# A change to a kernel

A Trainium2 kernel in raw Bass. Each change is traced through the code before it is run; then its result is given, and at the end why.

## The kernel

This version passes the check below. Parts that the changes do not touch are left out, as marked.

~~~python
# ... lines 1 to 7 stand in the diff
    u32 = mybir.dt.uint32
    i32 = mybir.dt.int32
    ALU = mybir.AluOpType
    ACT = mybir.ActivationFunctionType
    AX = mybir.AxisListType.X
    ds = bass.ds
    P = 128
    B, S, D = x.shape
    M = ctx_tokens.shape[1]
    HD = Wv.shape[1]
    DH = 64
    H = HD // DH
    E, _, F = w1.shape
    TOP = 2
    NT = B * S // P
    TB = S // P
    KD = D // P
    NP = HD // P
    NF = F // P
    HM = H * M
    CH = 512
    NCH = S // CH
    BANK = 512
    NQ = B * TOP
    SCALE = DH ** -0.5
    EPS = 1e-5
    LEAD, LAG = 2, 3
# ... lines 35 to 37 left out
    cursor = [(nc.sbuf_base + 63) // 64 * 64]
    def place(name, shape, dtype=f32, at=None):
        size = 4
        for n in shape[1:]:
            size *= n
        offset = cursor[0] if at is None else at[0]
        t = nc.alloc_sbuf_tensor_at(name, shape, dtype, offset=offset)
        (cursor if at is None else at)[0] = offset + (size + 31) // 32 * 32
        return t
    xt = place("xt", [P, NT, D])
    ident = place("ident", [P, P])
# ... lines 49 to 55 stand in the diff
    ve_p = place("ve_p", [P, TB])
    nu_p = place("nu_p", [P, TB])
    ve_x = place("ve_x", [P, NT])
    ve_y = place("ve_y", [P, NT])
    dm = place("dm", [P, TB])
    nu = place("nu", [P, TB])
    gg = place("gg", [1, 2])
# ... lines 63 to 68 stand in the diff
    rep = place("rep", [P, KD])
    repb = place("repb", [P, KD, P])
    lg = place("lg", [P, E])
# ... lines 72 to 92 left out
    cursor[0] = (cursor[0] + 63) // 64 * 64
    first = [cursor[0]]
    wk_sb = place("wk_sb", [P, KD, HD], at=first)
    wv_sb = place("wv_sb", [P, KD, HD], at=first)
    wo_sb = place("wo_sb", [P, NP, D], at=first)
    wqT = place("wqT", [P, NP, D], at=first)
    kT_sb = place("kT_sb", [P, NP, B, M], at=first)
# ... lines 100 to 105 stand in the diff
    w1_hi = [place("w1_hi_0", [P, KD, F], f32r, at=first2)]
    w1_lo = [place("w1_lo_0", [P, KD, F], f32r, at=first2)]
    w2_hi = [place("w2_hi_0", [P, NF, D], f32r, at=first2)]
    w2_lo = [place("w2_lo_0", [P, NF, D], f32r, at=first2)]
# ... lines 110 to 115 stand in the diff
    a_hi = place("a_hi", [P, KD, B * HM], f32r, at=second)
    a_lo = place("a_lo", [P, KD, B * HM], f32r, at=second)
    vw = place("vw", [P, B * NP, 2 * D], f32r, at=second)
    sx_home = [second[0]]
    sx = place("sx", [P, 2, HM], at=second)
# ... lines 121 to 129 stand in the diff
    stage_w2.append(place("stage_w2_1", [P, NF, D], at=second2))
    w1_hi.append(place("w1_hi_1", [P, KD, F], f32r, at=second2))
    w1_lo.append(place("w1_lo_1", [P, KD, F], f32r, at=second2))
    w2_hi.append(place("w2_hi_1", [P, NF, D], f32r, at=second2))
# ... lines 134 to 138 left out
    def as_f32(ap):
        return ap.bitcast(f32)
    stack = ExitStack()
    with stack:
        ps = stack.enter_context(nc.psum_tensor("ps", [P, 8, BANK], f32))
        def sem(name):
            return stack.enter_context(nc.semaphore(name))
        ld_ctx, ld_wo = (sem("ld_" + n) for n in ("ctx", "wo"))
# ... lines 147 to 153 stand in the diff
        tile_done, tile_ready = sem("tile_done"), sem("tile_ready")
        ident_ready, zeros_ready, rows_ready = sem("ident_ready"), sem("zeros_ready"), sem("rows_ready")
        warm_ready, guess_ready = sem("warm_ready"), sem("guess_ready")
        bias_done = sem("bias_done")
        tanh_done, tg_spread, tg_ready = sem("tanh_done"), sem("tg_spread"), sem("tg_ready")
        grp_done, grp_act, grp_dve = sem("grp_done"), sem("grp_act"), sem("grp_dve")
# ... lines 160 to 167 stand in the diff
        pT_done, phi_ready, plo_ready, out_done, x1_done = (
            sem(n) for n in ("pT_done", "phi_ready", "plo_ready", "out_done", "x1_done"))
        y_ready, yT_done, yhi_ready, ylo_ready = (
# ... lines 171 to 177 stand in the diff
        w_hi_done, w_lo_done = sem("w_hi_done"), sem("w_lo_done")
        h_done, gelu_done, hhi_ready, hlo_ready, w2_done = (
            sem(n) for n in ("h_done", "gelu_done", "hhi_ready", "hlo_ready", "w2_done"))
# ... lines 181 to 185 left out
        LOGITS = [2, 7]
# ... lines 187 to 206 left out
        T_END = NT - CH // P
# ... lines 208 to 228 left out
        oT0_ready, oT1_ready, oTT_done, x2_done, stored = (
            sem(n) for n in ("oT0_ready", "oT1_ready", "oTT_done", "x2_done", "stored"))
        A0, V0 = [("A", i) for i in range(8)], [("vT", 0), ("vT", 1)] + [("VW", i) for i in range(4)]
        LATE = {5: ("VW", 4), 7: ("VW", 6)}
        late_groups = [(kind, i + odd) for kind, i in LATE.values() for odd in range(2)]
# ... lines 234 to 240 stand in the diff
        ACT_READS = [("kT", 0), ("kT", 1), ("vT", 0)]
        reader = {}
        counts = {"act": 0, "dve": 0}
        for kind, i in groups:
# ... lines 245 to 248 left out
        def a_part(w, i):
            half, ct, odd = i // 4, i // 2 % 2, i % 2
            return w[:, ct, :].rearrange("p (b u m x) -> p u m b x", b=B, u=4, x=M)[:, 2 * half + odd, :, :, :]
        def wait_group_read(eng, kind, i):
            who, n = reader[(kind, i)]
            eng.wait_ge(grp_act if who == "act" else grp_dve, n)
        STEPS = list(range(-LEAD, NT + LAG))
        Y_WITH_X = {8: 0, 9: 1, 10: 2, 11: 3, 12: 4, 13: 6}
        Y_AFTER = {12: 5, 13: 7}
# ... lines 258 to 264 stand in the diff
        def active(t):
            return 0 <= t < NT
        def wait_pos(eng, s, v):
            if v > 0:
                eng.wait_ge(s, v)
        block = stack.enter_context(nc.Block())
        @block.sync
        def _(sp):
# ... lines 273 to 291 stand in the diff
            sp.dma_start(b2_rows[:, :], b2[:, :]).then_inc(ld_b2, 16)
            sp.wait_ge(grp_done, len(groups))
            for q in range(NQ):
                b, slot = q // TOP, q % TOP
                if q < TOP:
                    sp.wait_ge(*((x1_done, 1) if slot == 0 else (scores_done, NT)))
# ... lines 298 to 303 stand in the diff
                    for half in range(2):
                        cols = slice(half * F // 2, (half + 1) * F // 2)
                        sp.dma_start(stage_w1[slot][:, :, cols], w1_e[:, :, cols]).then_inc(staged_half[half], 16)
                else:
                    sp.dma_start(stage_w1[slot][:, :, :], w1_e).then_inc(staged_w1[slot], 16)
                sp.dma_start(stage_w2[slot][:, :, :],
                             w2[ds(e, 1), :, :].rearrange("o (k p) n -> p (o k) n", p=P)).then_inc(staged_w2[slot], 16)
            for i in range(T_END // 2):
                b, t = i * 2 // TB, i * 2 % TB
                sp.wait_ge(x2_done, i + 1)
# ... lines 314 to 319 left out
        def _(pool):
            nc.gpsimd.memset(ident[:, :], 0.0).then_inc(zeros_ready, 1)
            pool.wait_ge(zeros_ready, 1)
            nc.gpsimd.affine_select(out=ident[:, :], in_=ident[:, :], compare_op=ALU.not_equal, fill=1.0,
                                    base=0, pattern=[[-1, P]], channel_multiplier=1).then_inc(ident_ready, 1)
            nc.gpsimd.memset(ones_row[:, :], 1.0).then_inc(rows_ready, 1)
            for e in range(E):
                last = nc.gpsimd.memset(iota[:, e:e + 1], float(e))
# ... lines 328 to 333 left out
            def newton(t0, t1, rstd, var, guess):
                r, n = rstd[:, t0:t1], t1 - t0
                v, u = ve_p[:, 0:n], nu_p[:, 0:n]
                tt, ts = nc.gpsimd.tensor_tensor, nc.gpsimd.tensor_scalar
                pool.wait_ge(guess_ready, guess)
                link(ts(v, var[:, t0:t1], -0.5, None, ALU.mult))
                for _ in range(3):
                    link(tt(u, v, r, ALU.mult))
                    link(tt(u, u, r, ALU.mult))
                    link(ts(u, u, 1.5, None, ALU.add))
                    link(tt(r, u, r, ALU.mult))
            def y_rstds(i):
                newton(*Y_PARTS[i], rstd2, ve_y, len(X_PARTS) + i + 1)
                pool.sem_inc(y_rstd, 1)
# ... lines 348 to 362 stand in the diff
                    pool.wait_ge(recip_done, t + 1)
                    for half in range(2):
                        hs = slice(half * H // 2, (half + 1) * H // 2)
# ... lines 366 to 377 stand in the diff
                if t == Y_PARTS[3][0]:
                    pool.wait_ge(guess_ready, len(X_PARTS) + 4)
# ... lines 380 to 386 stand in the diff
        def _(act):
            act.dma_start(wk_sb[:, :, 0:HD // 2], Wk.rearrange("(k p) n -> p k n", p=P)[:, :, 0:HD // 2]).then_inc(ld_wk[0], 16)
            act.dma_start(gg[:, 0:1], g_xattn.rearrange("(o n) -> o n", o=1)).then_inc(ld_g, 16)
            act.dma_start(gg[:, 1:2], g_ffn.rearrange("(o n) -> o n", o=1)).then_inc(ld_g, 16)
            def y_high(t, bank, c0, until):
                act.wait_ge(yT_done, until)
                for k in range(KD):
                    last = nc.scalar.activation(yT_hi[:, k, t * P:(t + 1) * P],
# ... lines 395 to 404 left out
            def w2_high(half):
# ... lines 406 to 408 left out
                nc.scalar.activation(w2_hi[0][:, rows, :], stage_w2[0][:, rows, :], ACT.Copy,
                                     scale=swt[:, 0:1]).then_inc(w_hi_done, 1)
# ... lines 411 to 414 left out
            def group(kind, i):
                n = number[(kind, i)]
                bank = ps[:, GRP_BANK[(kind, i)], :]
                if kind in ("kT", "vT"):
                    act.wait_ge(grp_done, n + 1)
                    dst = kT_sb if kind == "kT" else vT_sb
                    nc.scalar.activation(dst[:, 4 * i:4 * i + 4, :, :].rearrange("p m b j -> p (m b j)"), bank, ACT.Copy,
                                         scale=SCALE if kind == "kT" else 1.0).then_inc(grp_act, 1)
                if kind == "A":
                    act.wait_ge(grp_done, n + 1)
                    nc.scalar.activation(a_part(a_hi, i), bank.rearrange("p (m b x) -> p m b x", m=4, b=B),
                                         ACT.Copy).then_inc(grp_hi, 1)
                if kind == "VW":
                    if i % 4 == 0:
                        act.wait_ge(bias_done, i // 4 + 1)
                    else:
                        act.wait_ge(grp_done, n + 1)
                    act.wait_ge(tg_ready, 1)
# ... lines 433 to 463 stand in the diff
                t = s - 2
                if active(t):
                    for half in range(2):
# ... lines 467 to 469 left out
                        nc.scalar.activation(pT_hi[:, par, 4 * half:4 * half + 4, :],
                                             ps[:, 4 + half, :].rearrange("p (m i) -> p m i", m=4),
                                             ACT.Copy).then_inc(phi_ready, 1)
                if s == 2:
                    heads(1)
                t = s - 1
                if active(t) and t >= 2:
                    exp_half(t)
# ... lines 478 to 484 stand in the diff
                    group(*V0[5])
                for y in (Y_WITH_X.get(s), Y_AFTER.get(s)):
                    if y is not None:
# ... lines 488 to 503 left out
            def finish(b, c):
                sum_is_through(act, b, c)
                nc.scalar.activation(oT[:, 0, c * CH:(c + 1) * CH], ps[:, 2 * c, :], ACT.Identity,
                                     bias=b2sel[:, b, 0:1]).then_inc(oT0_ready, 1)
# ... lines 508 to 521 left out
            for q in range(NQ):
# ... lines 523 to 528 left out
                def chunk(c):
                    for f in range(NF):
# ... lines 531 to 534 left out
                        nc.scalar.activation(gel[:, f % 4, :], ps[:, h_bank, :], ACT.Gelu,
                                             bias=b1sel[:, b, slot, f:f + 1]).then_inc(gelu_done, 1)
# ... lines 537 to 554 left out
        def _(dve):
            ln = [0]
            def link(ins):
                ln[0] += 1
                ins.then_inc(ln_step, 1)
                dve.wait_ge(ln_step, ln[0])
# ... lines 561 to 574 stand in the diff
                    link(ts(r.bitcast(i32), v.bitcast(i32), -0.5, float(0x5F3759DF), ALU.mult, ALU.add))
                for part in (1, 2, 3):
                    if part in parts:
                        link(stt(u, v, -0.5, r, ALU.mult, ALU.mult))
                        link(tt(u, u, r, ALU.mult))
                        link(stt(r, u, 1.5, r, ALU.add, ALU.mult))
            stats_at = [0]
            stats_of = {}
            def x_stats(i, tiles):
                dve.wait_ge(ld_x[i], 16)
                for t in tiles:
                    nc.vector.bn_stats(stats1[:, t, :], xt[:, t, :]).then_inc(stats_done, 1)
                    stats_at[0] += 1
                    stats_of[t] = stats_at[0]
# ... lines 589 to 595 stand in the diff
                bank = ps[:, GRP_BANK[(kind, i)], :]
                if kind == "ctxT":
                    dve.wait_ge(grp_done, n + 1)
                    nc.vector.tensor_copy(ctxT[:, :, :], bank[:, 0:D].rearrange("p (k i) -> p k i", k=KD)).then_inc(grp_dve, 1)
                if kind == "vT":
                    dve.wait_ge(grp_done, n + 1)
                    nc.vector.tensor_copy(vT_sb[:, 4 * i:4 * i + 4, :, :].rearrange("p m b j -> p (m b j)"),
                                          bank).then_inc(grp_dve, 1)
                if kind == "A":
                    dve.wait_ge(grp_hi, HI_AT[(kind, i)])
                    nc.vector.tensor_tensor(a_part(a_lo, i), bank.rearrange("p (m b x) -> p m b x", m=4, b=B),
                                            as_f32(a_part(a_hi, i)), ALU.subtract).then_inc(grp_dve, 1)
                if kind == "VW":
                    dve.wait_ge(tg_ready, 1)
                    dve.wait_ge(grp_hi, HI_AT[(kind, i)])
                    nc.vector.scalar_tensor_tensor(vw[:, 2 * i:2 * i + 2, D:2 * D],
                                                   bank.rearrange("p (m n) -> p m n", m=2), tg[:, 0:1],
                                                   as_f32(vw[:, 2 * i:2 * i + 2, 0:D]), ALU.mult,
                                                   ALU.subtract).then_inc(grp_dve, 1)
            def out_bias(b):
                dve.wait_ge(ld_bo, 16)
# ... lines 617 to 643 stand in the diff
                    if s != NT + 1:
                        residual_stats(s - LAG)
                if s == 4:
# ... lines 647 to 662 left out
                if active(t):
                    q = (par - 1) % 2
                    dve.wait_ge(exp_done, t + 1)
                    nc.vector.tensor_reduce(sm[:, q, 0:H // 2], sx[:, q, 0:BANK].rearrange("p (h m) -> p h m", m=M),
                                            AX, ALU.add).then_inc(sum_done, 1)
                    dve.wait_ge(sum_done, t + 1)
# ... lines 669 to 691 stand in the diff
                if active(t):
# ... lines 693 to 698 stand in the diff
                if active(t):
                    dve.wait_ge(max_done, t + 1)
                    wait_pos(dve, pT_done, 2 * (t - 1))
                    nc.vector.tensor_tensor(sx[:, par, 0:BANK].rearrange("p (h m) -> p h m", m=M),
                                            sc[:, 0:H // 2, :],
                                            mx[:, par, 0:H // 2].unsqueeze(2).broadcast_to([P, H // 2, M]),
                                            ALU.add).then_inc(sub_done, 1)
# ... lines 706 to 711 left out
                if s == 1:
                    group(*V0[5])
                if s in LATE:
# ... lines 715 to 721 stand in the diff
                    if y is not None:
                        y_tile(y)
                if s == ROUTE0 - 1:
# ... lines 725 to 743 left out
            def y_guess(i):
                t0, t1 = Y_PARTS[i]
# ... lines 746 to 894 left out
        def _(pe):
# ... lines 896 to 904 left out
            def group(kind, i):
                bank = ps[:, GRP_BANK[(kind, i)], :]
                if GRP_BEFORE[(kind, i)]:
                    wait_group_read(pe, *GRP_BEFORE[(kind, i)])
                if kind == "ctxT":
                    pe.wait_ge(ident_ready, 1)
                    pe.wait_ge(ld_ctx, 16)
                    for k in range(KD):
                        last = nc.tensor.transpose(bank[:, k * P:(k + 1) * P], ctx_sb[:, k * P:(k + 1) * P], ident[:, :])
                if kind in ("kT", "vT"):
                    w_sb = wk_sb if kind == "kT" else wv_sb
                    pe.wait_ge(ld_wk[i] if kind == "kT" else ld_wv[i], 16)
                    wait_group_read(pe, "ctxT", 0)
                    for m in range(4):
                        for k in range(KD):
                            c0 = (4 * i + m) * P
                            last = mm(bank[:, m * P:(m + 1) * P], w_sb[:, k, c0:c0 + P], ctxT[:, k, :],
                                      start=(k == 0), stop=(k == KD - 1))
                last.then_inc(grp_done, 1)
            def two_banks(kind, i):
                banks = []
                for odd in range(2):
                    banks.append(ps[:, GRP_BANK[(kind, i + odd)], :])
                    if GRP_BEFORE[(kind, i + odd)]:
                        wait_group_read(pe, *GRP_BEFORE[(kind, i + odd)])
                return banks
            def score_pair(i):
# ... lines 932 to 938 stand in the diff
                        last = mm(banks[odd][:, m * P:(m + 1) * P], wqT[r, 4 * half + m, ct * P:(ct + 1) * P],
                                  kT_sb[r, 4 * half + m, :, :].rearrange("p b j -> p (b j)"), start=True, stop=True)
                        if m == 3:
                            last.then_inc(grp_done, 1)
            def value_pair(i):
# ... lines 944 to 947 left out
                for c in range(2):
                    for pos in range(2):
                        m = 4 * half + 2 * c + pos
                        for odd in range(2):
                            r = slice(odd * DH, (odd + 1) * DH)
                            last = mm(banks[odd][pos * M:(pos + 1) * M, c * D:(c + 1) * D], vT_sb[r, m, b, :],
# ... lines 954 to 966 left out
            def step(s, par):
                t = s - 2
                if active(t):
                    if t == 0:
                        wait_group_read(pe, "VW", 1)
                    for half in range(2):
                        pe.wait_ge(mul_done, 2 * t + half + 1)
                        wait_pos(pe, plo_ready, 2 * t + half - 1)
                        for m in range(4):
                            c0 = (4 * half + m) * P
                            last = nc.tensor.transpose(ps[:, 4 + half, m * P:(m + 1) * P],
                                                       sx[:, par, c0:c0 + P], ident[:, :])
                        last.then_inc(pT_done, 1)
                if s in EARLY:
                    pe.wait_ge(sub_done, NT)
                    if s == NT:
                        pe.wait_ge(w1_first, 1)
                    else:
                        pe.wait_ge(w_lo_done, 1)
                    for f in EARLY[s]:
                        if EARLY_BANK[f] == 3:
                            pe.wait_ge(head_done, NT)
                        first_layer(0, 0, f)
# ... lines 990 to 1011 stand in the diff
                if active(t):
                    if t == 1:
                        wait_group_read(pe, "vT", 0)
# ... lines 1015 to 1017 left out
                    if s - 1 in LATE:
                        wait_group_read(pe, LATE[s - 1][0], LATE[s - 1][1] + 1)
                    pe.wait_ge(xlo_ready, t + 1)
                    wait_pos(pe, sub_done, t - 1)
                    wait_pos(pe, head_done, t - 1)
                    if t == ROUTE0 + 1:
                        pe.wait_ge(idx_ready, 1)
                    boff = (t // TB) * HM
                    for c in range(2):
# ... lines 1027 to 1033 stand in the diff
                if s == 0:
                    group("vT", 1)
                    value_pair(0)
                    pe.wait_ge(sub_done, 1)
# ... lines 1038 to 1043 left out
                if active(t):
                    if t % TB == 0:
                        wait_group_read(pe, "VW", 4 * (t // TB) + 3)
                    wait_pos(pe, x1_done, t - 1)
                    bm = (t // TB) * NP
                    acc = ps[:, 6, par * D:(par + 1) * D]
                    for m in range(NP):
# ... lines 1051 to 1057 stand in the diff
                        last = three(acc, pT_hi[:, par, m, :], pT_lo[:, par, m, :], vh, vl, m == 0, m == NP - 1)
                    last.then_inc(out_done, 1)
            def y_transpose(t, bank, c0):
                pe.wait_ge(y_ready, t + 1)
                for k in range(KD):
                    last = nc.tensor.transpose(ps[:, bank, c0 + k * P:c0 + (k + 1) * P],
                                               yb[:, t % 2, k * P:(k + 1) * P], ident[:, :])
                last.then_inc(yT_done, 1)
            def route(b):
# ... lines 1067 to 1069 left out
                for k in range(KD):
                    last = mm(ps[:, LOGITS[b], D:D + E], repb[:, k, :], gate_sb[:, k, :], start=(k == 0), stop=(k == KD - 1))
                last.then_inc(logits_done, 1)
            def first_layer(q, c, f):
                slot, n = q % TOP, (c + q * NCH) * NF + f
                tok = (c + q // TOP * NCH) * CH
                first = q == 0 and c == 0
# ... lines 1077 to 1079 left out
                for k in range(KD):
                    hi, lo = (w[slot][:, k, f * P:(f + 1) * P] for w in (w1_hi, w1_lo))
                    last = three(ps[:, h_bank, :], hi, lo, yT_hi[:, k, ds(tok, CH)], yT_lo[:, k, ds(tok, CH)],
# ... lines 1083 to 1112 left out
            def second_layer(q, c, f):
# ... lines 1114 to 1126 left out
                for d in range(KD):
                    hi, lo = (w[slot][:, f, d * P:(d + 1) * P] for w in (w2_hi, w2_lo))
                    acc = ps[:, ds(c * KD + d, 1), :].rearrange("p o n -> p (o n)")
                    last = three(acc, hi, lo, h_hi[:, f % 4, :], h_lo[:, f % 4, :],
                                 slot == 0 and f == 0, slot == TOP - 1 and f == NF - 1)
                last.then_inc(w2_done, 1)
            def back(pair):
# ... lines 1134 to 1138 left out
                for j in range(2 * KD):
                    t0 = (2 * pair + j // KD) * P % S
                    last = nc.tensor.transpose(ps[:, back_bank(pair), j * P:(j + 1) * P],
# ... lines 1142 to 1184 left out
_INS = ["x", "ctx_1024", "g_xattn", "g_ffn", "L0_xattn_Wq", "L0_xattn_Wk", "L0_xattn_Wv", "L0_xattn_Wo",
        "L0_xattn_bo", "L0_ffn_gate_w", "L0_ffn_w1", "L0_ffn_b1", "L0_ffn_w2", "L0_ffn_b2"]
def _laid_out(a, name):
# ... lines 1188 to 1193 stand in the diff
    import concourse.bacc as _bacc
    from concourse import mybir as _mybir
    from concourse.bass_utils import run_bass_kernel_spmd as _run
    nc = _bacc.Bacc("TRN2", target_bir_lowering=False, num_devices=1)
    arrays, args = {}, []
    for name in _INS:
# ... lines 1200 to 1205 stand in the diff
    gated_cross_attention_moe_kernel(nc, *args, out)
    r = _run(nc, [arrays], core_ids=[0])
    return r.results[0]["out_0_dram"].reshape(shape)
~~~

## The check

Each version is built for the chip and then run in the instruction-level simulator with its race detector on. The run must end, and the outputs must be finite and agree with the reference within bounds. A version can fail by a data race, a semaphore race, a deadlock, NaN or inf, wrong values, a read of memory that it has not written, or a refusal by the build. The simulator fills memory that was never written with NaN and refuses most reads of bytes that still belong to an earlier tile.

## Change 1, to the kernel above

~~~diff
--- before.py
+++ after.py
@@ -1,7 +1,7 @@
 import concourse.bass as bass
 from concourse import mybir
 from contextlib import ExitStack
-def gated_cross_attention_moe_kernel(nc, x, ctx_tokens, g_xattn, g_ffn, Wq, Wk, Wv, Wo, bo,
+def gated_cross_attention_moe_kernel(nc, x, xT, ctx_tokens, g_xattn, g_ffn, Wq, Wk, Wv, Wo, bo,
                                      gate_w, w1, b1, w2, b2, out):
     f32 = mybir.dt.float32
     f32r = mybir.dt.float32r
@@ -49,7 +49,7 @@
     gate_sb = place("gate_sb", [P, KD, E])
     stats1 = place("stats1", [P, NT, 6])
     stats2 = stats1
-    mean1 = place("mean1", [P, NT])
+    wq_off = place("wq_off", [P, NP])
     rstd1 = place("rstd1", [P, NT])
     mean2 = place("mean2", [P, NT])
     rstd2 = place("rstd2", [P, NT])
@@ -63,6 +63,7 @@
     tg_row = place("tg_row", [1, 2])
     tg = place("tg", [P, 2])
     mx = place("mx", [P, 2, H])
+    mxs = place("mxs", [P, 2, H // 2])
     sm = place("sm", [P, 2, H])
     rs = place("rs", [P, 2, H])
     ysum = place("ysum", [P, KD, NT])
@@ -100,6 +101,9 @@
     vT_sb = place("vT_sb", [P, NP, B, M], at=first)
     ctx_sb = place("ctx_sb", [P, D], at=first)
     ctxT = place("ctxT", [P, KD, P], at=first)
+    XS0, XS1 = 6, 14
+    xs = [place("xs0", [P, XS0, KD, P], at=first),
+          place("xs1", [P, XS1 - XS0, KD, P], at=[cursor[0]])]
     first2 = [cursor[0]]
     stage_w1 = [place("stage_w1_0", [P, KD, F], at=first2)]
     stage_w2 = [place("stage_w2_0", [P, NF, D], at=first2)]
@@ -110,6 +114,7 @@
     first3 = [first2[0]]
     oT = place("oT", [P, KD, S], at=first2)
     yb = place("yb", [P, 2, D], at=first3)
+    xs.append(place("xs2", [P, NT - XS1, KD, P], at=first3))
     assert first3[0] <= first2[0]
     second = [max(first[0], first2[0])]
     second2 = [second[0]]
@@ -121,9 +126,9 @@
     third = [second[0]]
     pT_hi = place("pT_hi", [P, 2, NP, P], f32r, at=second)
     pT_lo = place("pT_lo", [P, 2, NP, P], f32r, at=second)
-    xT_hi = place("xT_hi", [P, 2, KD, P], f32r, at=second)
-    xT_lo = place("xT_lo", [P, 2, KD, P], f32r, at=second)
-    xn = place("xn", [P, 2, D], at=second)
+    XB = 3
+    xT_hi = place("xT_hi", [P, XB, KD, P], f32r, at=second)
+    xT_lo = place("xT_lo", [P, XB, KD, P], f32r, at=second)
     yT_hi = place("yT_hi", [P, KD, NT * P], f32r, at=second)
     yT_lo = place("yT_lo", [P, KD, NT * P], f32r, at=second)
     stage_w1.append(place("stage_w1_1", [P, KD, F], at=second2))
@@ -147,7 +152,7 @@
         ld_wv = [sem(f"ld_wv_{i}") for i in range(2)]
         ld_wq = [sem(f"ld_wq_{i}") for i in range(2)]
         ld_wk = [sem(f"ld_wk_{i}") for i in range(2)]
-        ld_x = [sem(f"ld_x_{i}") for i in range(4)]
+        ld_x = [sem(f"ld_x_{i}") for i in range(3)]
         ld_g, ld_bo, ld_gate, ld_b12 = sem("ld_g"), sem("ld_bo"), sem("ld_gate"), sem("ld_b12")
         ld_b2 = sem("ld_b2")
         mixT_done, mixT_ready, b2_done, b2_added = (sem(n) for n in ("mixT_done", "mixT_ready", "b2_done", "b2_added"))
@@ -160,8 +165,10 @@
         grp_hi = sem("grp_hi")
         stats_done, ln_step, pool_step = sem("stats_done"), sem("ln_step"), sem("pool_step")
         ln_ready, xc_ready = sem("ln_ready"), sem("xc_ready")
-        xn_ready, xT_done, xhi_ready, xlo_ready = (
-            sem(n) for n in ("xn_ready", "xT_done", "xhi_ready", "xlo_ready"))
+        xhi_ready, xlo_ready = (sem(n) for n in ("xhi_ready", "xlo_ready"))
+        ld_xT = [sem(f"ld_xT_{i}") for i in range(4)]
+        wq_sum, wq_mean, wq_act, wq_pool = (sem(n) for n in ("wq_sum", "wq_mean", "wq_act", "wq_pool"))
+        mxs_ready = sem("mxs_ready")
         scores_done, head_done, max_done, sub_done, exp_done, sum_done, recip_done, mul_done = (
             sem(n) for n in ("scores_done", "head_done", "max_done", "sub_done", "exp_done", "sum_done",
                              "recip_done", "mul_done"))
@@ -171,7 +178,7 @@
             sem(n) for n in ("y_ready", "yT_done", "yhi_ready", "ylo_ready"))
         rep_ready, logits_done, idx_ready, gap_ready, gap_done, sel_ready = (
             sem(n) for n in ("rep_ready", "logits_done", "idx_ready", "gap_ready", "gap_done", "sel_ready"))
-        y_rstd, x_rstd, xn_by_dve, w1_first = sem("y_rstd"), sem("x_rstd"), sem("xn_by_dve"), sem("w1_first")
+        y_rstd, x_rstd, w1_first = sem("y_rstd"), sem("x_rstd"), sem("w1_first")
         staged_w1 = [sem("staged_w1_0"), sem("staged_w1_1")]
         staged_half = [sem("staged_half_0"), sem("staged_half_1")]
         staged_w2 = [sem("staged_w2_0"), sem("staged_w2_1")]
@@ -234,7 +241,7 @@
         setup_groups = [("ctxT", 0), ("kT", 0), ("kT", 1)]
         groups = setup_groups + A0 + V0 + late_groups
         number = {g: n for n, g in enumerate(groups)}
-        GRP_BANK = dict(zip(groups, [0, 1, 2, 3, 4, 5, 6, 0, 1, 3, 4, 2, 6, 4, 5, 0, 6] + [0, 1] * len(LATE)))
+        GRP_BANK = dict(zip(groups, [0, 1, 2, 3, 4, 5, 6, 7, 1, 3, 4, 2, 6, 4, 5, 0, 6] + [0, 1] * len(LATE)))
         assert all(s % 2 == 1 for s in LATE)
         GRP_BEFORE = {g: next((h for h in reversed(groups[:n]) if GRP_BANK[h] == GRP_BANK[g]), None)
                       for n, g in enumerate(groups)}
@@ -258,7 +265,12 @@
         ROUTE0 = 14
         Y_PARTS = [(0, 4), (4, 8), (8, 12), (12, 16)]
         X_PARTS = [(0, TB // 2), (TB // 2, TB), (TB, NT)]
-        X_BY_DVE = X_PARTS[1][0]
+        XT_LOADS = [(0, 2), (2, XS0), (XS0, XS1), (XS1, NT)]
+        def x_raw(t):
+            part = 0 if t < XS0 else 1 if t < XS1 else 2
+            return xs[part][:, t - (0, XS0, XS1)[part], :, :]
+        def wait_x_raw(eng, t):
+            eng.wait_ge(ld_xT[next(i for i, (t0, t1) in enumerate(XT_LOADS) if t < t1)], 16)
         def run_steps(step):
             for s in STEPS:
                 step(s, s % 2)
@@ -273,19 +285,28 @@
             def load_x(i, b, t0, t1):
                 sp.dma_start(xt[:, b * TB + t0:b * TB + t1, :], x_rows[:, b, t0:t1, :]).then_inc(ld_x[i], 16)
             sp.dma_start(ctx_sb[:, :], ctx_tokens.rearrange("b m d -> (b m) d")).then_inc(ld_ctx, 16)
-            load_x(0, 0, 0, 2)
+            def load_xT(i):
+                t0, t1 = XT_LOADS[i]
+                part = 0 if t0 < XS0 else 1 if t0 < XS1 else 2
+                base = (0, XS0, XS1)[part]
+                sp.dma_start(xs[part][:, t0 - base:t1 - base, :, :], xT[:, t0:t1, :, :]).then_inc(ld_xT[i], 16)
             sp.dma_start(wk_sb[:, :, HD // 2:HD], Wk.rearrange("(k p) n -> p k n", p=P)[:, :, HD // 2:HD]).then_inc(ld_wk[1], 16)
-            load_x(1, 0, 2, TB // 2)
             for half in range(2):
                 blocks = slice(half * NP // 2, (half + 1) * NP // 2)
                 sp.dma_start(wqT[:, blocks, :], Wq[:, blocks, :]).then_inc(ld_wq[half], 16)
+            load_x(0, 0, 0, TB // 2)
+            load_xT(0)
             for half in range(2):
                 cols = slice(half * HD // 2, (half + 1) * HD // 2)
                 sp.dma_start(wv_sb[:, :, cols], Wv.rearrange("(k p) n -> p k n", p=P)[:, :, cols]).then_inc(ld_wv[half], 16)
-            load_x(2, 0, TB // 2, TB)
+            load_x(1, 0, TB // 2, TB)
             sp.dma_start(wo_sb[:, :, :], Wo.rearrange("(k p) n -> p k n", p=P)).then_inc(ld_wo, 16)
             sp.dma_start(bo_rows[:, :], bo.rearrange("(o n) -> o n", o=1).broadcast_to([M, D])).then_inc(ld_bo, 16)
-            load_x(3, 1, 0, TB)
+            load_xT(1)
+            load_x(2, 1, 0, TB)
+            sp.wait_ge(grp_done, number[("kT", 1)] + 1)
+            load_xT(2)
+            load_xT(3)
             sp.dma_start(gate_sb[:, :, :], gate_w.rearrange("(k p) e -> p k e", p=P)).then_inc(ld_gate, 16)
             sp.dma_start(b1T[:, :, :], b1.rearrange("e (f p) -> p e f", p=P), allow_slow_non_contiguous=True).then_inc(ld_b12, 16)
             sp.dma_start(b2T[:, :, :], b2.rearrange("e (k p) -> p e k", p=P), allow_slow_non_contiguous=True).then_inc(ld_b12, 16)
@@ -298,6 +319,8 @@
                 else:
                     sp.wait_ge(w_lo_done, PIECES0 + 2 * NCH * NF * (q - TOP))
                 sp.wait_ge(idx_ready, b + 1)
+                if q == 0:
+                    sp.wait_ge(xlo_ready, NT)
                 e = sp.value_load(idx[0:1, b, slot:slot + 1], min_val=0, max_val=E - 1)
                 w1_e = w1[ds(e, 1), :, :].rearrange("o (k p) n -> p (o k) n", p=P)
                 if q == 0:
@@ -348,15 +371,6 @@
             def step(s, par):
                 if s in (7, 11, 15):
                     y_rstds((s - 7) // 4)
-                t = s + LEAD
-                if active(t) and t != X_BY_DVE:
-                    wait_pos(pool, xT_done, t - 1)
-                    tile = xt[:, ds(t, 1), :].rearrange("p o d -> p (o d)")
-                    nc.gpsimd.tensor_tensor(xn[:, par, :], tile, mean1[:, ds(t, 1)].broadcast_to([P, D]),
-                                            ALU.subtract).then_inc(xc_ready, 1)
-                    pool.wait_ge(xc_ready, t + (t < X_BY_DVE))
-                    nc.gpsimd.tensor_tensor(xn[:, par, :], xn[:, par, :], rstd1[:, ds(t, 1)].broadcast_to([P, D]),
-                                            ALU.mult).then_inc(xn_ready, 1)
                 t = s - 1
                 if active(t):
                     q = (par - 1) % 2
@@ -366,12 +380,22 @@
                         pr = sx[:, q, half * BANK:(half + 1) * BANK].rearrange("p (h m) -> p h m", m=M)
                         nc.gpsimd.tensor_tensor(pr, pr, rs[:, q, hs].unsqueeze(2).broadcast_to([P, H // 2, M]),
                                                 ALU.mult).then_inc(mul_done, 1)
-                if s == 1:
-                    newton(*X_PARTS[1], rstd1, ve_x, 2)
-                    pool.sem_inc(x_rstd, 1)
-                if s == 4:
-                    newton(*X_PARTS[2], rstd1, ve_x, 3)
-            pool.wait_ge(guess_ready, 1)
+                if active(s + LEAD):
+                    x_low(s + LEAD)
+                if s in (-1, 1, 4):
+                    x_rstds((-1, 1, 4).index(s))
+            def x_rstds(i):
+                newton(*X_PARTS[i], rstd1, ve_x, i + 1)
+                pool.sem_inc(x_rstd, 1)
+            def x_low(t):
+                pool.wait_ge(xhi_ready, t + 1)
+                nc.gpsimd.tensor_tensor(xT_lo[:, t % XB, :, :], x_raw(t), as_f32(xT_hi[:, t % XB, :, :]),
+                                        ALU.subtract).then_inc(xlo_ready, 1)
+            for half in range(2):
+                pool.wait_ge(wq_mean, half + 1)
+                for m in range(4 * half + 2, 4 * half + 4):
+                    last = nc.gpsimd.tensor_tensor(wqT[:, m, :], wqT[:, m, :], wq_off[:, m:m + 1].broadcast_to([P, D]), ALU.add)
+                last.then_inc(wq_pool, 1)
             run_steps(step)
             pool.wait_ge(sel_ready, 1)
             for t in range(TB, NT):
@@ -380,7 +404,7 @@
                 pool.wait_ge(yT_done, t - 1)
                 nc.gpsimd.tensor_tensor(yb[:, t % 2, :], xt[:, t, :], mean2[:, t:t + 1].broadcast_to([P, D]),
                                         ALU.subtract).then_inc(xc_ready, 1)
-                pool.wait_ge(xc_ready, NT + t - TB)
+                pool.wait_ge(xc_ready, t - TB + 1)
                 nc.gpsimd.tensor_tensor(yb[:, t % 2, :], yb[:, t % 2, :], rstd2[:, t:t + 1].broadcast_to([P, D]),
                                         ALU.mult).then_inc(y_ready, 1)
         @block.scalar
@@ -433,31 +457,40 @@
                     nc.scalar.activation(vw[:, 2 * i:2 * i + 2, 0:D], bank.rearrange("p (m n) -> p m n", m=2),
                                          ACT.Copy, scale=tg[:, 0:1]).then_inc(grp_hi, 1)
             def x_high(t):
-                act.wait_ge(xT_done, t + 1)
-                wait_pos(act, scores_done, t - 1)
-                nc.scalar.activation(xT_hi[:, t % 2, :, :], ps[:, 7, 0:D].rearrange("p (k i) -> p k i", k=KD),
-                                     ACT.Copy).then_inc(xhi_ready, 1)
+                wait_x_raw(act, t)
+                wait_pos(act, scores_done, t - XB + 1)
+                nc.scalar.activation(xT_hi[:, t % XB, :, :], x_raw(t), ACT.Copy).then_inc(xhi_ready, 1)
+            def wq_centred(half):
+                act.wait_ge(wq_mean, half + 1)
+                for m in range(4 * half, 4 * half + 2):
+                    last = nc.scalar.activation(wqT[:, m, :], wqT[:, m, :], ACT.Identity, bias=wq_off[:, m:m + 1])
+                last.then_inc(wq_act, 1)
             group("kT", 0)
+            wq_centred(0)
             group("kT", 1)
-            for g in A0[:7]:
+            wq_centred(1)
+            for g in A0[:6]:
                 group(*g)
             x_high(0)
-            group(*A0[7])
+            x_high(1)
+            for g in A0[6:]:
+                group(*g)
             group("vT", 0)
-            x_high(1)
             def exp_half(t):
                 act.wait_ge(sub_done, t + 1)
-                nc.scalar.activation(sx[:, t % 2, 0:BANK], sx[:, t % 2, 0:BANK], ACT.Exp).then_inc(exp_done, 1)
+                nc.scalar.activation(sx[:, t % 2, 0:BANK], sx[:, t % 2, 0:BANK], ACT.Exp,
+                                     scale=rstd1[:, t:t + 1]).then_inc(exp_done, 1)
             def heads(t):
                 par = t % 2
-                act.wait_ge(max_done, t + 1)
+                act.wait_ge(mxs_ready, t + 1)
                 wait_pos(act, pT_done, 2 * (t - 1))
                 for h in range(H // 2, H):
                     if t < 2 and h == H // 2 + 3:
                         exp_half(t)
                     c0 = h * M
                     last = nc.scalar.activation(sx[:, par, c0:c0 + M], ps[:, 2 * par + 1, c0 - BANK:c0 - BANK + M],
-                                                ACT.Exp, bias=mx[:, par, h:h + 1],
+                                                ACT.Exp, bias=mxs[:, par, h - H // 2:h - H // 2 + 1],
+                                                scale=rstd1[:, t:t + 1],
                                                 accum_out=sm[:, par, h:h + 1])
                 last.then_inc(head_done, 1)
             def step(s, par):
@@ -478,7 +511,7 @@
                 if s == 1:
                     for g in V0[2:5]:
                         group(*g)
-                t = s + 1
+                t = s + LEAD
                 if active(t) and t >= 2:
                     x_high(t)
                 if s == 1:
@@ -561,14 +594,16 @@
             def norm(t0, t1, mean, rstd, var, parts=range(4)):
                 tiles, n = slice(t0, t1), t1 - t0
                 me, ce, mo, co = (stats1[:, tiles, i] for i in (1, 2, 4, 5))
-                m, r = mean[:, tiles], rstd[:, tiles]
+                m, r = None if mean is None else mean[:, tiles], rstd[:, tiles]
                 v, d, u = var[:, tiles], dm[:, 0:n], nu[:, 0:n]
                 tt, ts, stt = nc.vector.tensor_tensor, nc.vector.tensor_scalar, nc.vector.scalar_tensor_tensor
                 if 0 in parts:
                     tt(d, me, mo, ALU.subtract)
-                    tt(m, me, mo, ALU.add)
+                    if mean is not None:
+                        tt(m, me, mo, ALU.add)
                     link(tt(v, ce, co, ALU.add))
-                    ts(m, m, 0.5, None, ALU.mult)
+                    if mean is not None:
+                        ts(m, m, 0.5, None, ALU.mult)
                     tt(d, d, d, ALU.mult)
                     link(ts(v, v, 1.0 / D, EPS, ALU.mult, ALU.add))
                     link(stt(v, d, 0.25, v, ALU.mult, ALU.add))
@@ -589,7 +624,7 @@
             def x_norm(i):
                 t0, t1 = X_PARTS[i]
                 dve.wait_ge(stats_done, stats_of[t1 - 1])
-                norm(t0, t1, mean1, rstd1, ve_x, range(4) if i == 0 else (0,))
+                norm(t0, t1, None, rstd1, ve_x, (0,))
                 dve.sem_inc(guess_ready, 1)
             def group(kind, i):
                 n = number[(kind, i)]
@@ -617,27 +652,26 @@
                 dve.wait_ge(grp_done, number[("VW", 4 * b)] + 1)
                 head0 = ps[0:M, GRP_BANK[("VW", 4 * b)], 0:D]
                 nc.vector.tensor_tensor(head0, head0, bo_rows[:, :], ALU.add).then_inc(bias_done, 1)
-            def x_low(t):
-                q = t % 2
-                src = ps[:, 7, 0:D].rearrange("p (k i) -> p k i", k=KD)
-                dve.wait_ge(xhi_ready, t + 1)
-                nc.vector.tensor_tensor(xT_lo[:, q, :, :], src, as_f32(xT_hi[:, q, :, :]),
-                                        ALU.subtract).then_inc(xlo_ready, 1)
+            def wq_means(half):
+                blocks = slice(4 * half, 4 * half + 4)
+                dve.wait_ge(ld_wq[half], 16)
+                nc.vector.tensor_reduce(wq_off[:, blocks], wqT[:, blocks, :], AX, ALU.add).then_inc(wq_sum, 1)
+                dve.wait_ge(wq_sum, half + 1)
+                nc.vector.tensor_scalar(wq_off[:, blocks], wq_off[:, blocks], -1.0 / D, None, ALU.mult).then_inc(wq_mean, 1)
             nc.vector.memset(warm_w[:, :], 0.0).then_inc(warm_ready, 1)
             dve.sem_inc(hlo_ready, FREE_GELS)
             group("ctxT", 0)
-            x_stats(0, range(0, 2))
-            x_stats(1, range(2, TB // 2))
-            x_norm(0)
+            for half in range(2):
+                wq_means(half)
+            x_stats(0, range(0, TB // 2))
             dve.wait_ge(tg_spread, 1)
             nc.vector.tensor_copy(tg[:, :], ps[:, 7, 0:2]).then_inc(tg_ready, 1)
-            for g in A0[:6]:
+            for g in A0[:4]:
                 group(*g)
-            x_low(0)
-            for g in A0[6:]:
+            x_norm(0)
+            for g in A0[4:]:
                 group(*g)
-            x_low(1)
-            x_stats(2, range(TB // 2, TB))
+            x_stats(1, range(TB // 2, TB))
             def step(s, par):
                 if active(s - LAG):
                     residual(s - LAG)
@@ -669,23 +703,9 @@
                     dve.wait_ge(head_done, t + 1)
                     wait_pos(dve, mul_done, 2 * (t - 1))
                     nc.vector.reciprocal(rs[:, q, :], sm[:, q, :]).then_inc(recip_done, 1)
-                if s + LEAD == X_BY_DVE:
-                    x = s + LEAD
-                    dve.wait_ge(x_rstd, 1)
-                    dve.wait_ge(xT_done, x - 1)
-                    nc.vector.tensor_scalar(xn[:, par, :], xt[:, x, :], mean1[:, x:x + 1], rstd1[:, x:x + 1],
-                                            ALU.subtract, ALU.mult).then_inc(xn_by_dve, 1)
                 if s == 1:
                     for g in V0[2:5]:
                         group(*g)
-                t = s + 1
-                if active(t) and t >= 2:
-                    q = (par + 1) % 2
-                    if s in Y_WITH_X:
-                        dve.wait_ge(yhi_ready, Y_WITH_X[s] + 1)
-                    dve.wait_ge(xhi_ready, t + 1)
-                    nc.vector.tensor_tensor(xT_lo[:, q, :, :], ps[:, 7, 0:D].rearrange("p (k i) -> p k i", k=KD),
-                                            as_f32(xT_hi[:, q, :, :]), ALU.subtract).then_inc(xlo_ready, 1)
                 if s in Y_WITH_X:
                     y_low(Y_WITH_X[s], 7, D, Y_WITH_X[s] + 1)
                 t = s
@@ -693,6 +713,10 @@
                     dve.wait_ge(scores_done, t + 1)
                     sc = ps[:, 2 * par:2 * par + 2, :].rearrange("p a (h m) -> p (a h) m", m=M)
                     nc.vector.tensor_reduce(mx[:, par, :], sc, AX, ALU.max, negate=True).then_inc(max_done, 1)
+                    dve.wait_ge(max_done, t + 1)
+                    dve.wait_ge(x_rstd, next(i for i, (t0, t1) in enumerate(X_PARTS) if t < t1) + 1)
+                    nc.vector.tensor_scalar(mxs[:, par, :], mx[:, par, H // 2:H], rstd1[:, t:t + 1], None,
+                                            ALU.mult).then_inc(mxs_ready, 1)
                     if LATE.get(s) == ("VW", 4):
                         out_bias(1)
                 t = s
@@ -715,7 +739,7 @@
                     for odd in range(2):
                         group(LATE[s][0], LATE[s][1] + odd)
                 if s in (2, 3):
-                    x_stats(3, range(TB + 4 * (s - 2), TB + 4 * (s - 2) + 4))
+                    x_stats(2, range(TB + 4 * (s - 2), TB + 4 * (s - 2) + 4))
                 if s == 14:
                     y_guess((s - 6) // 4)
                 for y in (Y_WITH_X.get(s + 1), Y_AFTER.get(s + 1)):
@@ -932,7 +956,8 @@
                 half, ct = i // 4, i // 2 % 2
                 banks = two_banks("A", i)
                 wait_group_read(pe, "kT", half)
-                pe.wait_ge(ld_wq[half], 16)
+                pe.wait_ge(wq_act, half + 1)
+                pe.wait_ge(wq_pool, half + 1)
                 for m in range(4):
                     for odd in range(2):
                         r = slice(odd * DH, (odd + 1) * DH)
@@ -990,22 +1015,9 @@
                 if s == ROUTE0:
                     pe.wait_ge(sub_done, s)
                     route(0)
-                t = s + 1
-                if active(t):
-                    q = (par + 1) % 2
-                    if t == X_BY_DVE:
-                        pe.wait_ge(xn_by_dve, 1)
-                    else:
-                        pe.wait_ge(xn_ready, t + (t < X_BY_DVE))
-                    wait_pos(pe, xlo_ready, t)
-                    if t == 0:
-                        pe.wait_ge(tg_ready, 1)
+                if s in Y_WITH_X:
                     wait_pos(pe, ylo_ready, len([1 for at in (Y_WITH_X, Y_AFTER) for n in at if n < s]))
-                    if s in Y_WITH_X:
-                        y_transpose(Y_WITH_X[s], 7, D)
-                    for k in range(KD):
-                        last = nc.tensor.transpose(ps[:, 7, k * P:(k + 1) * P], xn[:, q, k * P:(k + 1) * P], ident[:, :])
-                    last.then_inc(xT_done, 1)
+                    y_transpose(Y_WITH_X[s], 7, D)
                 if s == -1:
                     group("vT", 0)
                 t = s
@@ -1027,7 +1039,7 @@
                         if t < 2:
                             wait_group_read(pe, "A", 4 * c + 3)
                         for k in range(KD):
-                            lo, hi = xT_lo[:, par, k, :], xT_hi[:, par, k, :]
+                            lo, hi = xT_lo[:, t % XB, k, :], xT_hi[:, t % XB, k, :]
                             wh, wl = (w[:, k, ds(boff + c * BANK, BANK)] for w in (a_hi, a_lo))
                             last = three(ps[:, 2 * par + c, :], hi, lo, wh, wl, k == 0, k == KD - 1)
                     last.then_inc(scores_done, 1)
@@ -1051,7 +1063,6 @@
                         if m % 4 == 0:
                             pe.wait_ge(plo_ready, 2 * t + m // 4 + 1)
                         if m == 3 and s in Y_AFTER:
-                            pe.wait_ge(xlo_ready, s + 2)
                             pe.wait_ge(ylo_ready, Y_AFTER[s])
                             y_transpose(Y_AFTER[s], 7, D)
                         vh, vl = (vw[:, ds(bm + m, 1), c * D:(c + 1) * D].rearrange("p o n -> p (o n)") for c in range(2))
@@ -1188,6 +1199,10 @@
     import numpy as _np
     if name == "L0_xattn_Wq":
         a = a.T.reshape(-1, 128, a.shape[0]).transpose(1, 0, 2)
+    if name == "xT":
+        b, s, d = a.shape
+        a = a.reshape(b, 128, s // 128, d // 128, 128).transpose(4, 0, 2, 3, 1)
+        a = a.reshape(128, b * s // 128, d // 128, 128)
     return _np.ascontiguousarray(a)
 def kernel(**inputs):
     import numpy as _np
@@ -1200,6 +1215,9 @@
         a = _laid_out(_np.asarray(inputs[name]), name)
         arrays[f"in_{name}_dram"] = a
         args.append(nc.dram_tensor(f"in_{name}_dram", a.shape, _mybir.dt.from_np(a.dtype), kind="ExternalInput").ap())
+    xT = _laid_out(_np.asarray(inputs["x"]), "xT")
+    arrays["in_xT_dram"] = xT
+    args.insert(1, nc.dram_tensor("in_xT_dram", xT.shape, _mybir.dt.from_np(xT.dtype), kind="ExternalInput").ap())
     shape = inputs["x"].shape
     out = nc.dram_tensor("out_0_dram", (shape[0] * shape[1], shape[2]), _mybir.dt.float32,
                          kind="ExternalOutput").ap()
~~~

### Trace

1. Inventory in diff order.
 - Signature gains `xT`. `mean1` is replaced by `wq_off` [P, NP]. `mxs` [P, 2, H//2] is new.
 - `xs0`, `xs1` and `xs2` are overlays in the first region. `xT_hi/lo` go from 2 to 3 slots and `xn` goes away.
 - `ld_x` shrinks to 3. `ld_xT`, `wq_*` and `mxs_ready` are new. `xn_ready`, `xT_done` and `xn_by_dve` are gone.
 - `GRP_BANK` moves the eighth group from bank 0 to bank 7.
 - SP has a new load order and an `xlo_ready` wait at q 0.
 - Pool loses the xn work. It gains `x_low`, `x_rstds` and half of the Wq centring, and the yb `xc_ready` count is rebased.
 - ACT: `x_high` reads SBUF, `wq_centred` is new, and exp takes `scale=rstd1`.
 - DVE: `norm` accepts mean None, `wq_means` and `mxs` are new, `x_low` is gone.
 - PE: the A groups wait for `wq_act` and `wq_pool`. The x transposes go, with their waits, among them `tg_ready`.
 - Host builds `xT`.

2. Algebra. Does centring Wq replace centring x? Row (p, m) of `wqT` holds D weights, and `wq_off` is -sum/D per row, so x·(W - mean W) = (x - mean x)·W. The factor rstd is positive, so the negated max scales too: exp(rstd·(s + mx)) in the first half and exp(rstd·s + `mxs`) in the second. These agree.

3. Sizes. T_END and the shapes give B 2, NT 16, TB 8, D 256, KD 2, M 64, HD 1024. `xs1` is 8·2·128·4 = 8192 bytes at `cursor[0]`, exactly over `wk_sb` (2·1024·4 = 8192). `load_xT(2)` stands behind `sp.wait_ge(grp_done, number[("kT", 1)] + 1)` = 3, and PE increments `grp_done` in order, so the Wk reads are over. `xs0` (6144 bytes) starts at 43008 relative and ends at 49152. `first2` after six weight buffers stands at 48·F bytes. F is not printed, but `f % 4` rings suggest F = 1024, hence 49152. Then `yb` takes 2048 bytes and `xs2` spans 51200 to 53248, past every first-region weight and inside `oT`. F = 512 would put it on `wqT`, and nothing printed establishes that.

4. Are the staged expert weights written over `xs` too early? SP waits `xlo_ready` 16 at q 0. Pool's `x_low` waits `xhi_ready`, so both readers of all 16 tiles are done. The w1/w2 conversions follow staging, and `oT` follows the second layer. Ordered.

5. Three-slot ring. At t = 3, `x_high` writes slot 0 after `scores_done` ≥ 1. At t = 15 it waits for 13, that is tile 12, the last user of slot 0. `xT_lo` inherits this through `xhi_ready`, and PE waits `xlo_ready` t+1. The new xT regions are 2·3072 = 6144 bytes, and the old were 4096 + 2048, so the yT offsets within the `second` region stay.

6. rstd. `x_rstds(0)` runs on Pool at s = -1 after `guess_ready` 1; DVE needs `x_rstd` 1 at t = 0. Part 1 comes at s = 1 and is needed at t = 4; part 2 at s = 4 and needed at t = 8. ACT's `exp_half` waits `sub_done`, issued after DVE's `x_rstd` wait, and `heads` waits `mxs_ready`. In `norm` with mean None, `tt(d, d, d)` still follows the linked wait on v, issued after d. Closed.

7. Loads and layout. Tiles 0–3 use `ld_x[0]`, 4–7 `ld_x[1]`, 8–15 `ld_x[2]`; the stats calls match. The host xT takes token = p·8 + t, which depends on `x_rows`, left out. An ACT pointer scale with pointer bias is legal, and the Pool operands are all SBUF.

8. Wq centring. ACT changes blocks 0, 1, 4, 5 and Pool changes 2, 3, 6, 7, each after `wq_mean`. PE waits for both counts (1, then 2) before reading. DVE's reduction finished before `wq_mean`. Ordered.

9. Banks. The zip gives ctxT 0, kT0 1, kT1 2, A0..A3 3, 4, 5, 6, A4 7, A5 1, A6 3, A7 4. Who else uses bank 7 this early? DVE does: `dve.wait_ge(tg_spread, 1)`, then `nc.vector.tensor_copy(tg[:, :], ps[:, 7, 0:2]).then_inc(tg_ready, 1)`. The tanh spread lies in bank 7 columns 0:2, and A4 writes columns 0:128 of that bank with `start=True` at m = 0.

10. What makes PE hold A4 until the copy is over? `GRP_BEFORE[("A", 4)]` is None, since no earlier group has bank 7. A5's predecessor is kT0, read by ACT. `wait_group_read(pe, "kT", half)` names ACT again. `wq_act` ≥ 2 and `wq_pool` ≥ 2 descend from `wq_mean` 2, and DVE issues that before `x_stats(0, ...)` and before the tg copy. None of these carries the copy's completion.

11. The old guard was `if t == 0: pe.wait_ge(tg_ready, 1)` before the first x transpose into bank 7, and the diff deletes it with that block. The old A4 went to bank 0 behind ctxT's read. The other `tg_ready` waits printed are on ACT and DVE for VW.

12. Could the unseen spread position save it? DVE reads A0 only after the tg copy, and PE's A6 (bank 3) waits for that read, so the spread has to be issued before A6. Before A4, A4's write is unordered with the DVE read. After A4, the spread writes over A4's bank while ACT reads it, unless an unseen wait stands there. The PE main sequence is left out; only an unseen wait ahead of A4 that covers the copy, such as one on `tg_ready`, would help, and the deleted line suggests the guard was at t == 0.

13. Is the window real? The DVE copy waits behind four `bn_stats` and `ld_x[0]`, a load queued after Wq, while PE needs only Wq centred and the kT reads. PE may well be in A4 at that time. The Trainium skill's PSUM page says that TensorE writing and VectorE reading one bank and quadrant together is a collision, with no arbitration.

14. Remaining places. The `y_transpose` uses of bank 7 from s = 8 wait on `ylo_ready` counts, and by then A4 has long been read. No wait cycle appears: SP's `grp_done` 3 needs only ctx and Wk, queued before it. The `xc_ready` count t - TB + 1 matches the Pool yb increments starting at 1.

15. Weighing. The foremost fault is the PE write of A4 into bank 7, unordered with DVE's copy of the tanh gates from bank 7. The race detector should report it before any value is compared. The reservation is the unseen PE prelude. Forecast: a data race on PSUM bank 7.

Verdict before the run: it fails with a data race (chance of passing: 24 in 100).

### Result

The version failed with a data race.

~~~text
PsumBankConflict: PSUM bank conflict (core 0): PE WRITE(ps) and the earlier DVE READ(ps) both use PSUM bank 7, partitions 0-31, and nothing orders them: the earlier instruction is DVE instruction #11 and engine PE is only synchronized with DVE instructions through #6.
Prior Instruction I-1440 : DVE TensorCopy wait:S[tg_spread]>=1 out=[dt.float32@tg_65_set:[[2, 128], [1, 2]]] in=[dt.float32@ps_set+3584:[[4096, 128], [1, 2]]]  update:S[tg_ready]++1
Current Instruction I-2867 :  PE Matmult wait:S[wq_pool]>=2 out=[dt.float32@ps_set+3584:[[4096, 128], [1, 128]]] in=[dt.float32@kT_sb_99_set+512:[[1024, 64], [1, 128]], dt.float32@wqT_98_set+1024:[[2048, 64], [1, 128]]] start_tensor_calc=True stop_tensor_calc=True tile_size=(64, 128) tile_position=(0, 0) 
~~~

## Trying a fix

Steps 9 to 11 found it. DVE instruction #11 is the `tg` copy from bank 7 (offset 3584); I-2867 is A4's first matmul. PE is ordered only through #6, the second `wq_mean`. `score_pair` gets a `tg_ready` wait before A4.

~~~diff
--- before.py
+++ after.py
@@ -959,4 +959,6 @@
                 pe.wait_ge(wq_act, half + 1)
                 pe.wait_ge(wq_pool, half + 1)
+                if i == 4:
+                    pe.wait_ge(tg_ready, 1)
                 for m in range(4):
                     for odd in range(2):
~~~

The wait orders every A4 write after DVE's copy, whose completion increments `tg_ready` to 1. The message shows that copy before A4 with `tg_spread` satisfied, so the spread likely precedes A4 and no cycle forms; the copy otherwise needs only earlier DVE work and `ld_x[0]`. Later bank 7 users follow A4's reads. The remaining risk is a hidden fault in the overlays, the left-out x layout or unseen waits, so a pass is more likely than not. Chance of passing: 80 in 100.

The patched version passed the check.

The pass confirms that the fault is cured and that the added wait closes no cycle; the patched version was not run on a chip. The patch keeps A4 in bank 7 and all of the change. It gives up the overlap of A4 and A5 with the `tg` copy, although A5 writes bank 1; `score_pair` interleaves the two. The spread's place before A4 was rightly marked likely. No other place to mend shows.

## Why change 1 failed

The deciding rule is the PSUM page of the Trainium skill: a TensorE write and a VectorE read may not meet in one bank and quadrant, and the chip does not arbitrate. Before the change A4 used bank 0 behind the ctxT read, and the `tg_ready` wait stood before the first x transpose into bank 7.

On a chip an overlap raises an error and may return wrong data; if A4 lands first, the gates are read from A4's products of `wqT` and `kT_sb`. A chip would be exposed too; not run.

The trace in hindsight. The trace's forecast was right. Steps 9 to 11 decided it.

Step 14 is false in "needs only ctx and Wk, queued before it": `grp_done` 3 also needs `ident_ready` and DVE's read of ctxT, and the first half of Wk is issued by ACT. No cycle follows. The same step says that the bank 7 `y_transpose` uses from s = 8 wait on `ylo_ready` counts; at s = 8 the count is 0, so `wait_pos` emits no wait for that first one.

Step 12 left the spread's place open. The patched version passes with PE waiting for `tg_ready` before A4, so the spread does not depend on A4, and the first run shows that no unseen wait protected the copy.

Step 3 guessed F = 1024 and step 7 left `x_rows` open; the patched version keeps the overlays and the layout, so its pass supports both, for the simulator only. It does not fix the value of F, which stays unprinted.

To carry over. When a buffer or group moves to another PSUM bank, or a block that holds a wait for a bank is deleted, list every engine's access to the bank, including ones outside the group table. Check that any two accesses by different engines to the same bank and quadrant are still ordered, directly or through other waits.
